# A change to a kernel

A Trainium2 kernel in Tile for eight cores. Each change is traced through the code before it is run; then its result is given, and at the end why.

## The reference

~~~python
import numpy as np
import jax
import jax.numpy as jnp
def _softmax(x, axis=-1):
    return jax.nn.softmax(x, axis=axis)
def _gelu(x):
    return jax.nn.gelu(x, approximate=True)
def _silu(x):
    return jax.nn.silu(x)
def _sigmoid(x):
    return jax.nn.sigmoid(x)
def _layernorm(x, axis=-1, eps=1e-05):
    m = jnp.mean(x, axis=axis, keepdims=True)
    v = jnp.var(x, axis=axis, keepdims=True)
    return (x - m) / jnp.sqrt(v + eps)
def _scatter_add(tgt, idx, src, axis=0):
    return tgt.at[idx].add(src)
def _segment_sum(src, seg, n):
    return jax.ops.segment_sum(src, seg, n)
kernel_name = 'mk_xattn_ffn_d1_seqx_r4_6b7252'
def setup_float32(seed: int=0):
    np.random.seed(seed)
    _w = jnp.asarray
    def _rec_inputs():
        import jax
        import jax.numpy as jnp
        _rk = jax.random.key(0)
        x = -0.000125 + 0.9999 * jax.random.normal(jax.random.fold_in(_rk, 1), (2, 512, 1024), jnp.float32)
        _lenS = 512 - jax.random.randint(jax.random.fold_in(_rk, 7), (2,), 0, max(1, 512 // 4) + 1, jnp.int32)
        _lenS2 = 1024 - jax.random.randint(jax.random.fold_in(_rk, 8), (2,), 0, max(1, 1024 // 4) + 1, jnp.int32)
        _ctx_4096P = jax.random.normal(jax.random.fold_in(_rk, 11), (2, 16, 1024), jnp.float32)
        _ctx_4096c = jax.random.dirichlet(jax.random.fold_in(_rk, 511), 0.3 * jnp.ones((16,), jnp.float32), (2, 1024))
        _ctx_4096t = jnp.einsum('bsk,bkd->bsd', _ctx_4096c, _ctx_4096P)
        _ctx_4096t = _ctx_4096t * jax.lax.rsqrt(jnp.mean(jnp.square(_ctx_4096t)) + 1e-12) * 0.953939
        ctx_4096 = -5.72187e-05 + 0.999849 * (_ctx_4096t + 0.3 * jax.random.normal(jax.random.fold_in(_rk, 611), (2, 1024, 1024), jnp.float32))
        return (x, ctx_4096)
    x, ctx_4096 = _rec_inputs()
    def _L0_xattn_setup():
        import jax, jax.numpy as jnp
        import numpy as np
        QMIN = 0.0
        QMAX = 255.0
        def fake_quant(x, scale, zp):
            s = scale.reshape(())
            z = zp.reshape(())
            q = jnp.clip(jnp.round(x / s + z), QMIN, QMAX)
            return (q - z) * s
        key = jax.random.key(0)
        k1, k2 = jax.random.split(key)
        B, M, K, N = (4, 512, 1024, 1024)
        x1 = jax.random.normal(k1, (B, M, K), dtype=jnp.float32)
        x2 = jax.random.normal(k2, (B, K, N), dtype=jnp.float32)
        x1_scale = jnp.full((1,), 8.0 / 255.0, dtype=jnp.float32)
        x1_zp = jnp.full((1,), 128.0, dtype=jnp.float32)
        x2_scale = jnp.full((1,), 8.0 / 255.0, dtype=jnp.float32)
        x2_zp = jnp.full((1,), 128.0, dtype=jnp.float32)
        return {'x1': x1, 'x2': x2, 'x1_scale': x1_scale, 'x1_zp': x1_zp, 'x2_scale': x2_scale, 'x2_zp': x2_zp}
    _L0_xattn_all = _L0_xattn_setup()
    _L0_xattn_in = {k: v for k, v in _L0_xattn_all.items() if k in ('x1_scale', 'x1_zp', 'x2_scale', 'x2_zp')}
    del _L0_xattn_all
    def _L0_ffn_setup():
        import jax, jax.numpy as jnp
        import numpy as np
        B, S, D_IN, D_OUT = (2, 512, 1024, 1024)
        E, K, R = (8, 2, 16)
        SCALING = 32.0 / 16.0
        key = jax.random.key(0)
        ks = jax.random.split(key, 6)
        x = jax.random.normal(ks[0], (B, S, D_IN), dtype=jnp.float32)
        gate_w = jax.random.normal(ks[1], (E, D_IN), dtype=jnp.float32) * 0.02
        base_w = jax.random.normal(ks[2], (D_OUT, D_IN), dtype=jnp.float32) * 0.02
        base_b = jax.random.normal(ks[3], (D_OUT,), dtype=jnp.float32) * 0.02
        lora_A = jax.random.normal(ks[4], (E, R, D_IN), dtype=jnp.float32) * 0.02
        lora_B = jax.random.normal(ks[5], (E, D_OUT, R), dtype=jnp.float32) * 0.02
        return {'x': x, 'gate_w': gate_w, 'base_w': base_w, 'base_b': base_b, 'lora_A': lora_A, 'lora_B': lora_B}
    _L0_ffn_all = _L0_ffn_setup()
    _L0_ffn_in = {k: v for k, v in _L0_ffn_all.items() if k in ('gate_w', 'base_w', 'base_b', 'lora_A', 'lora_B')}
    del _L0_ffn_all
    return {'x': x, 'ctx_4096': ctx_4096, 'L0_xattn_x1_scale': _L0_xattn_in['x1_scale'], 'L0_xattn_x1_zp': _L0_xattn_in['x1_zp'], 'L0_xattn_x2_scale': _L0_xattn_in['x2_scale'], 'L0_xattn_x2_zp': _L0_xattn_in['x2_zp'], 'L0_ffn_gate_w': _L0_ffn_in['gate_w'], 'L0_ffn_base_w': _L0_ffn_in['base_w'], 'L0_ffn_base_b': _L0_ffn_in['base_b'], 'L0_ffn_lora_A': _L0_ffn_in['lora_A'], 'L0_ffn_lora_B': _L0_ffn_in['lora_B']}
def reference_float32(x, ctx_4096, L0_xattn_x1_scale, L0_xattn_x1_zp, L0_xattn_x2_scale, L0_xattn_x2_zp, L0_ffn_gate_w, L0_ffn_base_w, L0_ffn_base_b, L0_ffn_lora_A, L0_ffn_lora_B):
    import jax
    import jax.numpy as jnp
    def _L0_xattn_ref(x1, x2, x1_scale, x1_zp, x2_scale, x2_zp):
        import jax, jax.numpy as jnp
        import numpy as np
        QMIN = 0.0
        QMAX = 255.0
        def fake_quant(x, scale, zp):
            s = scale.reshape(())
            z = zp.reshape(())
            q = jnp.clip(jnp.round(x / s + z), QMIN, QMAX)
            return (q - z) * s
        q1 = fake_quant(x1, x1_scale, x1_zp)
        q2 = fake_quant(x2, x2_scale, x2_zp)
        return jnp.matmul(q1, q2)
    def _L0_ffn_ref(x, gate_w, base_w, base_b, lora_A, lora_B):
        import jax, jax.numpy as jnp
        import numpy as np
        B, S, D_IN, D_OUT = (2, 512, 1024, 1024)
        E, K, R = (8, 2, 16)
        SCALING = 32.0 / 16.0
        gate_logits = jnp.einsum('bsd,ed->bse', x, gate_w)
        weights, selected = jax.lax.top_k(gate_logits, K)
        weights = jax.nn.softmax(weights.astype(jnp.float32), axis=2).astype(x.dtype)
        result = jnp.einsum('bsd,od->bso', x, base_w) + base_b
        w_full = jnp.sum(jax.nn.one_hot(selected, E, dtype=x.dtype) * weights[..., None], axis=2)
        low = jnp.einsum('bsd,erd->ebsr', x, lora_A)
        lora_out = jnp.einsum('ebsr,eor,bse->bso', low, lora_B, w_full)
        result = result + SCALING * lora_out
        return result
    x = x + _L0_xattn_ref(_layernorm(x, axis=-1), ctx_4096, L0_xattn_x1_scale, L0_xattn_x1_zp, L0_xattn_x2_scale, L0_xattn_x2_zp)
    x = x + _L0_ffn_ref(_layernorm(x, axis=-1), L0_ffn_gate_w, L0_ffn_base_w, L0_ffn_base_b, L0_ffn_lora_A, L0_ffn_lora_B)
    return x
_drawn_inputs = setup_float32
def setup_float32(seed=0):
    import zlib
    import numpy as np
    out = dict(_drawn_inputs(seed))
    spreads = {}
    factors = {'L0_ffn_gate_w': 8.0, 'L0_ffn_base_b': 64.0, 'L0_ffn_lora_A': 8.0, 'L0_ffn_lora_B': 8.0}
    for name, (base, spread) in spreads.items():
        noise = np.random.default_rng([zlib.crc32(name.encode()), seed]).standard_normal(out[name].shape)
        drawn = base * np.exp(spread * noise) if base else spread * noise
        out[name] = jnp.asarray(drawn.astype(out[name].dtype))
    for name, factor in factors.items():
        out[name] = (out[name] * factor).astype(out[name].dtype)
    return out
def setup_inputs():
    return {k: jnp.asarray(v).astype(jnp.bfloat16) for k, v in setup_float32(0).items()}
def reference(**inputs):
    out = reference_float32(**{k: v.astype(jnp.float32) for k, v in inputs.items()})
    return jax.tree.map(lambda v: v.astype(jnp.bfloat16), out)
~~~

## The kernel

This version passes the check below.

~~~python
from concourse import bass, mybir
from concourse.libnrt import PhysicalAddress, get_dma_mask_from_physical, logical_to_physical_core_id
from concourse.masks import make_identity
F32 = mybir.dt.float32
BF16 = mybir.dt.bfloat16
F16 = mybir.dt.float16
ALU = mybir.AluOpType
AF = mybir.ActivationFunctionType
ET = mybir.EngineType
P = 128
D = 1024
E = 8
R = 16
EPS = 1e-5
OFF = 1024.0
HALF = 512
Q = 256
AG = R + 1
QR = 32
def input_shard_spec():
    return {
        "x": ("core_a", ("core_b", "hbm"), None),
        "ctx_4096": ("core_a", None, None),
        "L0_ffn_lora_A": (("core_a", "core_b", "hbm"), None, None),
        "L0_ffn_gate_w": (("core_a", "core_b", "hbm"), None),
    }
def _phys(logical, arm):
    return logical_to_physical_core_id(logical % 128, arm.node_id_4, trn_type="TRN2")
def kernel(tc, ins, outs):
    nc = tc.nc
    out = outs[0][:, :, :].flatten_outer_dims()
    x = ins["x"][:, :, :].flatten_outer_dims()
    ctx = ins["ctx_4096"][:, :, :].flatten_outer_dims()
    W = ins["L0_ffn_base_w"][:, :]
    Bv = ins["L0_ffn_base_b"]
    A = ins["L0_ffn_lora_A"][:, :, :]
    LB, G = ins["L0_ffn_lora_B"][:, :, :], ins["L0_ffn_gate_w"][:, :]
    sc = [ins[f"L0_xattn_{n}"] for n in ("x1_scale", "x1_zp", "x2_scale", "x2_zp")]
    v, s, g, pe, sy = nc.vector, nc.scalar, nc.gpsimd, nc.tensor, nc.sync
    with (
        tc.sbuf_pool(name="const", bufs=1) as cp,
        tc.sbuf_pool(name="work", bufs=1) as wp,
        tc.psum_pool(name="pst", bufs=3) as pst,
        tc.psum_pool(name="psm", bufs=1) as psm,
    ):
        def col(nm, n=1, dt=F32):
            return cp.tile([P, n], dt, name=nm)
        eva = wp.tile([P, 8, 9, AG], BF16, name="eva")
        ev = [wp.tile([P, 8, 8 if q else 9, QR], BF16, name=f"ev{q}") for q in range(4)]
        res = [wp.tile([P, 8, Q], BF16, name=f"res{q}") for q in range(4)]
        mine = [wp.tile([P, Q], BF16, name=f"mine{q}") for q in range(4)]
        scal = col("scal", 4, BF16)
        idh = cp.tile([P, P], F16, name="idh")
        def load_scal(eng, i):
            eng.dma_start(scal[:, i : i + 1], sc[i][:].rearrange("(a b) -> a b", b=1).broadcast_to([P, 1]))
        with tc.manual_schedule():
            for i in (2, 3):
                load_scal(g, i)
            make_identity(nc, idh[:])
        with (
            tc.manual_schedule(),
            tc.collective(
                replica_groups=[list(range(8))],
                shared_outs=[t[:] for t in [eva] + ev + res],
                sems=15,
            ) as cc,
        ):
            nhalf = col("nhalf")
            v.memset(nhalf[:], -0.5)
            xt = wp.tile([P, D], BF16, name="xt")
            cv = ctx.rearrange("(h p j) n -> p h j n", h=2, j=4)
            ct = [wp.tile([P, 2, D], BF16, name=f"ct{c}") for c in range(4)]
            wa = wp.tile([QR + AG, D], BF16, name="wa")
            ws = wp.tile([3 * QR, D], BF16, name="ws")
            bvt = wp.tile([2, D], BF16, name="bvt")
            lbt = wp.tile([64, E, 256], BF16, name="lbt")
            def load_ctx(eng, j):
                eng.dma_start(ct[j // 2][:, j % 2], cv[:, j // 4, j % 4, :])
            sy.dma_start(xt[:, 0:HALF], x[:, 0:HALF])
            s.dma_start(xt[:, HALF:], x[:, HALF:])
            load_scal(s, 0)
            load_ctx(sy, 0)
            load_scal(s, 1)
            load_ctx(sy, 1)
            load_ctx(sy, 2)
            pid = nc.sync.partition_id()
            Wv = W.rearrange("(q r i) d -> q r i d", q=4, i=QR)
            sy.dma_start(wa[0:QR], Wv[0:1, bass.ds(pid, 1)].rearrange("q r i d -> q (r i) d"))
            load_ctx(sy, 3)
            onesm = cp.tile([P, P], BF16, name="onesm")
            v.memset(onesm[:], 1.0)
            warm = col("warm")
            s.activation(warm[:], nhalf[:], AF.Sigmoid)
            s.dma_start(wa[QR : QR + R, :], A.rearrange("e r d -> (e r) d"))
            s.dma_start(wa[QR + R :, :], G)
            for j in range(4, 8):
                load_ctx(sy, j)
            sy.dma_start(lbt[:], LB.rearrange("e (p j) r -> p e (j r)", j=16))
            sy.dma_start(ws[:], Wv[1:4, bass.ds(pid, 1)].rearrange("q r i d -> q (r i) d"))
            sy.dma_start(bvt[:], Bv[:].rearrange("(a b) -> a b", a=1).broadcast_to([2, D]))
            zt = cp.tile([P, HALF], BF16, name="zt")
            v.memset(zt[:], 0.0)
            onesc = col("onesc", 1, F16)
            v.memset(onesc[:], 1.0)
            onesr = cp.tile([2, P], BF16, name="onesr")
            v.memset(onesr[:], 1.0)
            idb = cp.tile([P, P], BF16, name="idb")
            dummy = psm.tile([P, HALF], F32, name="o1")
            def keep_warm(n):
                for _ in range(n):
                    pe.matmul(dummy[:], zt[:, 0:P], zt[:], start=True, stop=True)
            keep_warm(13)
            st1 = cp.tile([P, 2, 6], F32, name="st1")
            for h in range(2):
                v.bn_stats(st1[:, h, :], xt[:, h * HALF : (h + 1) * HALF])
            mv1 = col("mv1", 2)
            v.bn_aggr(mv1[:], st1[:])
            rstd1 = col("rstd1")
            ve1 = col("ve1")
            v.tensor_scalar(ve1[:], mv1[:, 1:2], EPS, None, op0=ALU.add)
            g.tensor_tensor(rstd1[:], ve1[:], nhalf[:], op=ALU.pow)
            v.tensor_copy(idb[:], idh[:])
            nm1 = col("nm1")
            v.tensor_scalar(nm1[:], mv1[:, 0:1], -1.0, None, op0=ALU.mult)
            rs = col("rs", 4)
            zo = col("zo", 4)
            def prep(i):
                v.reciprocal(rs[:, i : i + 1], scal[:, i : i + 1])
                v.tensor_scalar(zo[:, i + 1 : i + 2], scal[:, i + 1 : i + 2], OFF, None, op0=ALU.add)
            prep(0)
            prep(2)
            nz1 = col("nz1")
            rs1, z1o, rs2, z2o = rs[:, 0:1], zo[:, 1:2], rs[:, 2:3], zo[:, 3:4]
            q2 = [wp.tile([P, 2, D], F16, name=f"q2_{c}") for c in range(4)]
            def p1(eng, b, lo=0, hi=D):
                o_, i_ = q2[b // 2][:, b % 2, lo:hi], ct[b // 2][:, b % 2, lo:hi]
                if eng is s:
                    s.activation(o_, i_, AF.Identity, scale=rs2, bias=z2o)
                else:
                    eng.tensor_scalar(o_, i_, rs2, z2o, op0=ALU.mult, op1=ALU.add)
            y = [psm.tile([P, HALF], F32, name=f"y{h}") for h in range(2)]
            q1 = wp.tile([P, D], F16, name="q1")
            q1T = wp.tile([P, 2, 4, P], F16, name="q1T")
            def p2(b, lo=0, hi=D):
                o_ = q2[b // 2][:, b % 2, lo:hi]
                v.tensor_scalar(o_, o_, OFF, OFF + 255.0, op0=ALU.max, op1=ALU.min)
            def mm1(b, hs=(0, 1)):
                for h in hs:
                    pe.matmul(
                        y[h][:],
                        q1T[:, b // 4, b % 4, :],
                        q2[b // 2][:, b % 2, h * HALF : (h + 1) * HALF],
                        start=False,
                        stop=b == 7,
                    )
            a1 = col("a1")
            v.tensor_mul(a1[:], rstd1[:], rs1)
            nb1 = col("nb1")
            rcs = col("rcs")
            v.tensor_mul(rcs[:], rs1, rs2)
            v.tensor_scalar(nb1[:], nm1[:], a1[:], z1o, op0=ALU.mult, op1=ALU.add)
            L = cp.tile([P, P], BF16, name="L")
            v.tensor_scalar(L[:], idb[:], rcs[:], None, op0=ALU.mult)
            p1(s, 0)
            p1(g, 1)
            sha = wp.tile([P, 9, QR + AG], BF16, name="sha")
            shw = wp.tile([P, 3, 8, QR], BF16, name="shw")
            tpa = pst.tile([P, 8, QR + AG + 1], BF16, name="tp")
            for k in range(8):
                pe.transpose(tpa[:, k, 0 : QR + AG], wa[:, k * P : (k + 1) * P], idb[0 : QR + AG, 0 : QR + AG])
            smt = psm.tile([P, HALF], F32, name="sm")
            lg = smt[:, P : P + E * AG].rearrange("p (e r) -> p e r", r=AG)
            rsum = smt[:, HALF - 1 :]
            wsum = smt[:, 272 : 272 + QR + AG]
            s.copy(sha[:, 0:8], tpa[:, :, 0 : QR + AG])
            tpq = [pst.tile([P, 4, P], F16, name="tp") for _ in range(2)]
            def quant(eng, h):
                sl = slice(h * HALF, (h + 1) * HALF)
                eng.tensor_scalar(q1[:, sl], xt[:, sl], a1[:], nb1[:], op0=ALU.mult, op1=ALU.add)
            def clamp(h):
                sl = slice(h * HALF, (h + 1) * HALF)
                v.tensor_scalar(q1[:, sl], q1[:, sl], OFF, OFF + 255.0, op0=ALU.max, op1=ALU.min)
                for j in range(4):
                    pe.transpose(tpq[h][:, j, :], q1[:, bass.ds(h * HALF + j, P, step=4)], idh[:])
            quant(v, 0)
            quant(g, 1)
            nz2o = col("nz2o")
            v.tensor_scalar(nz2o[:], z2o, -1.0, None, op0=ALU.mult)
            clamp(0)
            cs = col("cs")
            v.tensor_mul(cs[:], scal[:, 0:1], scal[:, 2:3])
            mrx = col("mrx")
            v.tensor_mul(mrx[:], mv1[:, 0:1], rcs[:])
            ncz = col("ncz")
            v.tensor_mul(ncz[:], nz2o[:], cs[:])
            for h in range(2):
                sl = slice(h * HALF, (h + 1) * HALF)
                pe.matmul(y[h][:], L[:], xt[:, sl], start=True, stop=False)
            p2(0)
            for lo, hi in ((0, 1), (1, 4)):
                v.tensor_scalar(q1T[:, 0, lo:hi], tpq[0][:, lo:hi], z1o, None, op0=ALU.subtract)
            mm1(0)
            for k in range(8):
                pe.matmul(wsum, onesm[:], sha[:, k], start=k == 0, stop=k == 7)
            p1(s, 2)
            s.copy(sha[:, 8], wsum)
            p1(g, 3)
            p2(1)
            mm1(1)
            clamp(1)
            v.tensor_scalar(nz1[:], z1o, -1.0, None, op0=ALU.mult)
            p2(2)
            mm1(2)
            p2(3)
            mm1(3)
            p1(s, 4, 0, HALF)
            s.activation(q1T[:, 1], tpq[1][:], AF.Identity, bias=nz1[:])
            def share(i, dst, src):
                inc = cc.remote_dma_broadcast_einops(
                    dst, src, remote_sem=cc.sems[i], repeat="R p k q -> S p R k q"
                )
                cc.wait_inc(cc.sems[i], inc, acquire=[dst])
            share(0, eva[:], sha[:, :, QR:])
            p1(g, 4, HALF + Q, D)
            p1(g, 5, HALF, D)
            p1(g, 6, 0, HALF)
            p1(g, 7, HALF + Q, D)
            p1(v, 4, HALF, HALF + Q)
            for k in range(8):
                pe.matmul(rsum, q1T[:, k // 4, k % 4, :], onesc[:], start=k == 0, stop=k == 7)
            p1(v, 5, 0, HALF)
            p2(4)
            mm1(4)
            hib = col("hib", 1, BF16)
            s.copy(hib[:], rcs[:])
            hif = col("hif")
            s.copy(hif[:], hib[:])
            ecs = col("ecs")
            s.activation(ecs[:], rcs[:], AF.Square, scale=(EPS * D) ** 0.5)
            lof = col("lof")
            s.activation(lof[:], hif[:], AF.Identity, scale=-1.0, bias=rcs[:])
            p1(s, 7, HALF, HALF + Q)
            p2(5)
            mm1(5)
            p1(v, 6, HALF, D)
            L2 = cp.tile([P, P], BF16, name="L2")
            s.activation(L2[:], idb[:], AF.Identity, scale=lof[:])
            p2(6)
            mm1(6)
            p1(v, 7, 0, HALF)
            for h in (1, 0):
                p2(7, h * HALF, (h + 1) * HALF)
                mm1(7, (h,))
            ctr = col("ctr")
            v.tensor_scalar(ctr[:], rsum, nz2o[:], mrx[:], op0=ALU.mult, op1=ALU.subtract)
            corr = col("corr")
            v.tensor_mul(corr[:], rsum, ncz[:])
            R2 = cp.tile([2, P], BF16, name="R2")
            v.tensor_scalar(R2[:], onesr[:], lof[0:2], None, op0=ALU.mult)
            v.tensor_scalar(R2[0:1], onesr[0:1], hif[0:1], None, op0=ALU.mult)
            tpw = psm.tile([P, 8, 3, QR], BF16, name="o1")
            for k in range(8):
                pe.transpose(
                    tpw[:, k].rearrange("p c q -> p (c q)"), ws[:, k * P : (k + 1) * P], idb[0 : 3 * QR, 0 : 3 * QR]
                )
            lb2 = wp.tile([64, 16, E, R], BF16, name="lb2")
            def put_lb2(eng, lo, hi):
                (s.copy if eng is s else eng.tensor_copy)(
                    lb2[:, :, lo:hi].rearrange("p j e r -> p e j r"),
                    lbt[:, lo:hi].rearrange("p e (j r) -> p e j r", r=R),
                )
            share(1, ev[0][:], sha[:, :, 0:QR])
            put_lb2(g, 0, 8)
            xr = wp.tile([P, D], BF16, name="xr")
            ss = col("ss", 2)
            s.activation(xr[:, HALF:], y[1][:], AF.Identity, bias=ctr[:], accum_out=ss[:, 1:2])
            v.tensor_scalar(xr[:, 0:HALF], y[0][:], ctr[:], None, op0=ALU.add, op1=ALU.add, accum_out=ss[:, 0:1])
            v.tensor_copy(shw[:, 0], tpw[:, :, 0])
            share(2, ev[1][:], shw[:, 0])
            junk = wp.tile([P, D], BF16, name="junk")
            vv = col("vv", 2)
            for h in (1, 0):
                sl = slice(h * HALF, (h + 1) * HALF)
                s.activation(junk[:, sl], xr[:, sl], AF.Square, accum_out=vv[:, h : h + 1])
            xrT = wp.tile([P, 8, P], BF16, name="xrT")
            def turn(h):
                tpx = pst.tile([P, 4, P], BF16, name="tp")
                for k in range(4):
                    pe.transpose(tpx[:, k, :], xr[:, (h * 4 + k) * P : (h * 4 + k + 1) * P], idb[:])
                v.tensor_copy(xrT[:, h * 4 : h * 4 + 4], tpx[:])
            turn(1)
            nmean = col("nmean")
            v.tensor_scalar(nmean[:], ss[:, 0:1], ss[:, 1:2], -1.0 / D, op0=ALU.add, op1=ALU.mult)
            turn(0)
            dmean = cp.tile([P, P], BF16, name="dmean")
            v.tensor_scalar(dmean[:], idb[:], nmean[:], None, op0=ALU.mult)
            v.tensor_copy(shw[:, 1:], tpw[:, :, 1:].rearrange("p k c q -> p c k q"))
            m2 = col("m2")
            g.tensor_mul(m2[:], nmean[:], nmean[:])
            g.tensor_scalar(m2[:], m2[:], -1.0 * D, ecs[:], op0=ALU.mult, op1=ALU.add)
            rr = col("rr")
            vs = col("vs")
            g.tensor_add(m2[:], m2[:], vv[:, 1:2])
            g.tensor_add(vs[:], vv[:, 0:1], m2[:])
            g.tensor_tensor(rr[:], vs[:], nhalf[:], op=ALU.pow)
            rstd = col("rstd")
            g.tensor_scalar(rstd[:], rr[:], 32.0, 0.0, op0=ALU.mult, op1=ALU.add)
            def add_rest(h):
                sl = slice(h * HALF, (h + 1) * HALF)
                pe.matmul(y[h][:], L2[:], xt[:, sl], start=False, stop=True, skip_group_check=True)
                pe.matmul(y[h][:], R2[:], bvt[:, sl], start=False, stop=True, skip_group_check=True)
            add_rest(0)
            x2b = wp.tile([P, D], F32, name="x2b")
            def put_x2b(h):
                s.activation(x2b[:, h * HALF : (h + 1) * HALF], y[h][:], AF.Identity, scale=cs[:], bias=corr[:])
            put_x2b(0)
            for q in (2, 3):
                share(q + 1, ev[q][:], shw[:, q - 1])
            for i, k in enumerate((4, 5, 6, 7, 0, 1, 2, 3)):
                pe.matmul(lg, xrT[:, k, :], eva[:, :, k, :], start=i == 0, stop=False)
            pe.matmul(lg, dmean[:], eva[:, :, 8, :], start=False, stop=True)
            mbs = cp.tile([P, P], BF16, name="mbs")
            mb = psm.tile([P, P], F32, name="o1")
            pe.matmul(mb[:], onesm[:], dmean[:], start=True, stop=True)
            s.copy(mbs[:], mb[:])
            BT = wp.tile([P, D], BF16, name="BT")
            def put_BT(h):
                BTv = BT[:, h * HALF : (h + 1) * HALF].rearrange("q (p j) -> q j p", j=16)
                s.copy(BTv, tpb[:, :, h * 32 : (h + 1) * 32])
            o = [psm.tile([P, Q], F32, name=nm) for nm in ("o0", "o1", "y0", "y1")]
            xnT = wp.tile([P, 8, P], BF16, name="xnT")
            def mm2(q, ks=range(8)):
                for k in ks:
                    pe.matmul(o[q][:], (xnT if q else xrT)[:, k, :], ev[q][:, :, k, :], start=k == 0, stop=False)
                if not q and ks[-1] == 7:
                    pe.matmul(o[q][:], dmean[:], ev[q][:, :, 8, :], start=False, stop=False)
            top = col("top", 8)
            v.max(top[:], lg[:, :, R])
            dl = col("dl", E)
            v.tensor_scalar(dl[:], lg[:, :, R], top[:, 1:2], None, op0=ALU.subtract)
            z = col("z", E)
            v.scalar_tensor_tensor(z[:], lg[:, :, R], top[:, 0:1], dl[:], op0=ALU.subtract, op1=ALU.add)
            tpb = pst.tile([P, 16, 64], BF16, name="tp")
            for j in range(16):
                pe.transpose(tpb[:, j, :], lb2[:, j].rearrange("p e r -> p (e r)"), idb[0:64, 0:64])
            mm2(0, range(5))
            sg = col("sg", E)
            s.activation(sg[:], z[:], AF.Sigmoid, scale=rstd[:])
            put_BT(0)
            put_BT(1)
            wm = col("wm", E)
            v.tensor_scalar(wm[:], dl[:], 0.0, 2.0, op0=ALU.is_ge, op1=ALU.mult)
            lowm = cp.tile([P, E, R], F32, name="lowm")
            v.tensor_mul(lowm[:], lg[:, :, 0:R], wm[:].unsqueeze(2).broadcast_to([P, E, R]))
            wl = cp.tile([P, E, R], BF16, name="wl")
            v.tensor_mul(wl[:], lowm[:], sg[:].unsqueeze(2).broadcast_to([P, E, R]))
            tpl = pst.tile([P, P], BF16, name="tp")
            pe.transpose(tpl[:], wl[:].rearrange("p e r -> p (e r)"), idb[:])
            wlT = cp.tile([P, P], BF16, name="wlT")
            v.tensor_copy(wlT[:], tpl[:])
            def centre(eng, h):
                sl = slice(h * 4, h * 4 + 4)
                eng.tensor_tensor(xnT[:, sl], xrT[:, sl], mbs[:].unsqueeze(1).broadcast_to([P, 4, P]), op=ALU.add)
            centre(g, 1)
            centre(v, 0)
            def finish(q):
                cl = slice(q * Q, (q + 1) * Q)
                pe.matmul(o[q][:], wlT[:], BT[:, cl], start=False, stop=True)
                v.scalar_tensor_tensor(mine[q][:], o[q][:], rstd[:], x2b[:, cl], op0=ALU.mult, op1=ALU.add)
            mm2(0, range(5, 8))
            finish(0)
            add_rest(1)
            put_x2b(1)
            for q in (1, 2, 3):
                mm2(q)
                finish(q)
            def sem(q, r):
                if r >= 4:
                    return cc.sems[5 + q]
                if q < 2 and r == 1:
                    return cc.sems[13 + q]
                return cc.sems[9 + q]
            outv = out.rearrange("(r p) f -> p r f", p=P)
            for arm in tc.SwitchCoreId([ET.Pool, ET.SP]):
                me = arm.logical % 8
                base = arm.logical - me
                if me:
                    dst = _phys(base, arm)
                    mask = get_dma_mask_from_physical(arm.pa.phys, dst)
                    pa = PhysicalAddress.from_phys(dst)
                    for q in range(4):
                        cc.remote_dma(
                            res[q][:, me, :],
                            mine[q][:],
                            remote_sem=sem(q, me),
                            pid=pa.pnc,
                            routing_id=pa.rid,
                            dma_engine_mask=mask,
                        )
                else:
                    bits = [0] + [
                        get_dma_mask_from_physical(_phys(base + r, arm), arm.pa.phys).bit_count()
                        for r in range(1, 8)
                    ]
                    def store(eng, q, lo, hi):
                        src = res[q][:, lo:hi] if lo else mine[q][:].unsqueeze(1)
                        if lo:
                            cc.wait_inc(sem(q, lo), sum(bits[lo:hi]), acquire=[src])
                        eng.dma_start(outv[:, lo:hi, q * Q : (q + 1) * Q], src)
                    for eng, q, lo, hi in (
                        (sy, 0, 0, 1),
                        (g, 0, 1, 2),
                        (sy, 1, 0, 1),
                        (g, 1, 1, 2),
                        (sy, 2, 0, 1),
                        (sy, 0, 2, 4),
                        (sy, 0, 4, 8),
                        (sy, 3, 0, 1),
                        (sy, 1, 2, 4),
                        (sy, 1, 4, 8),
                        (sy, 2, 1, 4),
                        (sy, 2, 4, 8),
                        (sy, 3, 1, 4),
                        (sy, 3, 4, 8),
                    ):
                        store(eng, q, lo, hi)
~~~

## The check

Each version is built for the chip and then run in the instruction-level simulator with its race detector on. The run must end, and the outputs must be finite and agree with the reference within bounds. A version can fail by a data race, a semaphore race, a deadlock, NaN or inf, wrong values, a read of memory that it has not written, or a refusal by the build. The simulator fills memory that was never written with NaN and refuses most reads of bytes that still belong to an earlier tile. Tile gives a tile its slot at its first write; tiles of one tag take their slots in the order in which the code first writes them, while other ready work may be reordered; a deadlock over slots is found when the kernel is built. The race detector takes semaphore waits and drains, with what follows from them, as order. Queue order serves between TensorE's matmuls and transposes, except in the row-tile case below; on another engine it does not order a compute instruction's write after an earlier compute instruction's read, whatever the distance. It also counts as data races, when nothing orders them, two engines on one PSUM bank and 32-partition quadrant, reads included; two matmuls from different row tiles of one tiling mode into one bank and quadrant; and two Pool instructions in which different Q7 cores both read or both write the same 16 partitions, the cores being counted from each operand's start partition. A wait on an engine's compute instruction covers its earlier compute instructions. Most reads of SBUF or PSUM bytes last written under another tensor's name are refused, padding included.

## Change 1, to the kernel above

~~~diff
--- before.py
+++ after.py
@@ -67,12 +67,17 @@
         ):
             nhalf = col("nhalf")
             v.memset(nhalf[:], -0.5)
+            zt = cp.tile([P, HALF], BF16, name="zt")
+            v.memset(zt[:], 0.0)
+            R2 = cp.tile([P, P], BF16, name="R2")
+            v.memset(R2[:], 0.0)
+            bvt = wp.tile([P, D], BF16, name="bvt")
+            v.memset(bvt[:], 0.0)
             xt = wp.tile([P, D], BF16, name="xt")
             cv = ctx.rearrange("(h p j) n -> p h j n", h=2, j=4)
             ct = [wp.tile([P, 2, D], BF16, name=f"ct{c}") for c in range(4)]
             wa = wp.tile([QR + AG, D], BF16, name="wa")
             ws = wp.tile([3 * QR, D], BF16, name="ws")
-            bvt = wp.tile([2, D], BF16, name="bvt")
             lbt = wp.tile([64, E, 256], BF16, name="lbt")
             def load_ctx(eng, j):
                 eng.dma_start(ct[j // 2][:, j % 2], cv[:, j // 4, j % 4, :])
@@ -97,9 +102,7 @@
                 load_ctx(sy, j)
             sy.dma_start(lbt[:], LB.rearrange("e (p j) r -> p e (j r)", j=16))
             sy.dma_start(ws[:], Wv[1:4, bass.ds(pid, 1)].rearrange("q r i d -> q (r i) d"))
-            sy.dma_start(bvt[:], Bv[:].rearrange("(a b) -> a b", a=1).broadcast_to([2, D]))
-            zt = cp.tile([P, HALF], BF16, name="zt")
-            v.memset(zt[:], 0.0)
+            sy.dma_start(bvt[0:2], Bv[:].rearrange("(a b) -> a b", a=1).broadcast_to([2, D]))
             onesc = col("onesc", 1, F16)
             v.memset(onesc[:], 1.0)
             onesr = cp.tile([2, P], BF16, name="onesr")
@@ -236,7 +239,7 @@
             hif = col("hif")
             s.copy(hif[:], hib[:])
             ecs = col("ecs")
-            s.activation(ecs[:], rcs[:], AF.Square, scale=(EPS * D) ** 0.5)
+            s.activation(ecs[:], rcs[:], AF.Square, scale=0.5 * EPS**0.5)
             lof = col("lof")
             s.activation(lof[:], hif[:], AF.Identity, scale=-1.0, bias=rcs[:])
             p1(s, 7, HALF, HALF + Q)
@@ -255,9 +258,7 @@
             v.tensor_scalar(ctr[:], rsum, nz2o[:], mrx[:], op0=ALU.mult, op1=ALU.subtract)
             corr = col("corr")
             v.tensor_mul(corr[:], rsum, ncz[:])
-            R2 = cp.tile([2, P], BF16, name="R2")
-            v.tensor_scalar(R2[:], onesr[:], lof[0:2], None, op0=ALU.mult)
-            v.tensor_scalar(R2[0:1], onesr[0:1], hif[0:1], None, op0=ALU.mult)
+            v.tensor_scalar(R2[0:2], onesr[:], lof[0:2], None, op0=ALU.mult)
             tpw = psm.tile([P, 8, 3, QR], BF16, name="o1")
             for k in range(8):
                 pe.transpose(
@@ -276,12 +277,14 @@
             s.activation(xr[:, HALF:], y[1][:], AF.Identity, bias=ctr[:], accum_out=ss[:, 1:2])
             v.tensor_scalar(xr[:, 0:HALF], y[0][:], ctr[:], None, op0=ALU.add, op1=ALU.add, accum_out=ss[:, 0:1])
             v.tensor_copy(shw[:, 0], tpw[:, :, 0])
+            nmean = col("nmean")
+            v.tensor_scalar(nmean[:], ss[:, 0:1], ss[:, 1:2], -1.0 / D, op0=ALU.add, op1=ALU.mult)
             share(2, ev[1][:], shw[:, 0])
             junk = wp.tile([P, D], BF16, name="junk")
             vv = col("vv", 2)
             for h in (1, 0):
                 sl = slice(h * HALF, (h + 1) * HALF)
-                s.activation(junk[:, sl], xr[:, sl], AF.Square, accum_out=vv[:, h : h + 1])
+                s.activation(junk[:, sl], xr[:, sl], AF.Square, scale=0.5 * D**-0.5, accum_out=vv[:, h : h + 1])
             xrT = wp.tile([P, 8, P], BF16, name="xrT")
             def turn(h):
                 tpx = pst.tile([P, 4, P], BF16, name="tp")
@@ -289,22 +292,21 @@
                     pe.transpose(tpx[:, k, :], xr[:, (h * 4 + k) * P : (h * 4 + k + 1) * P], idb[:])
                 v.tensor_copy(xrT[:, h * 4 : h * 4 + 4], tpx[:])
             turn(1)
-            nmean = col("nmean")
-            v.tensor_scalar(nmean[:], ss[:, 0:1], ss[:, 1:2], -1.0 / D, op0=ALU.add, op1=ALU.mult)
             turn(0)
+            v.tensor_scalar(R2[0:1], onesr[0:1], hif[0:1], None, op0=ALU.mult)
             dmean = cp.tile([P, P], BF16, name="dmean")
             v.tensor_scalar(dmean[:], idb[:], nmean[:], None, op0=ALU.mult)
             v.tensor_copy(shw[:, 1:], tpw[:, :, 1:].rearrange("p k c q -> p c k q"))
             m2 = col("m2")
             g.tensor_mul(m2[:], nmean[:], nmean[:])
-            g.tensor_scalar(m2[:], m2[:], -1.0 * D, ecs[:], op0=ALU.mult, op1=ALU.add)
-            rr = col("rr")
+            g.tensor_scalar(m2[:], m2[:], -0.25, ecs[:], op0=ALU.mult, op1=ALU.add)
+            rstd = col("rstd")
+            rstd2 = col("rstd2")
             vs = col("vs")
             g.tensor_add(m2[:], m2[:], vv[:, 1:2])
             g.tensor_add(vs[:], vv[:, 0:1], m2[:])
-            g.tensor_tensor(rr[:], vs[:], nhalf[:], op=ALU.pow)
-            rstd = col("rstd")
-            g.tensor_scalar(rstd[:], rr[:], 32.0, 0.0, op0=ALU.mult, op1=ALU.add)
+            g.tensor_tensor(rstd2[:], vs[:], nhalf[:], op=ALU.pow)
+            g.tensor_scalar(rstd[:], rstd2[:], 0.5, 0.0, op0=ALU.mult, op1=ALU.add)
             def add_rest(h):
                 sl = slice(h * HALF, (h + 1) * HALF)
                 pe.matmul(y[h][:], L2[:], xt[:, sl], start=False, stop=True, skip_group_check=True)
@@ -336,22 +338,24 @@
                     pe.matmul(o[q][:], dmean[:], ev[q][:, :, 8, :], start=False, stop=False)
             top = col("top", 8)
             v.max(top[:], lg[:, :, R])
-            dl = col("dl", E)
-            v.tensor_scalar(dl[:], lg[:, :, R], top[:, 1:2], None, op0=ALU.subtract)
-            z = col("z", E)
-            v.scalar_tensor_tensor(z[:], lg[:, :, R], top[:, 0:1], dl[:], op0=ALU.subtract, op1=ALU.add)
+            gl = col("gl", E)
+            v.tensor_copy(gl[:], lg[:, :, R])
+            nmid = col("nmid")
+            v.tensor_scalar(nmid[:], top[:, 0:1], top[:, 1:2], -0.5, op0=ALU.add, op1=ALU.mult)
+            wm = col("wm", E)
+            v.tensor_scalar(wm[:], gl[:], top[:, 1:2], 2.0, op0=ALU.is_ge, op1=ALU.mult)
+            nmr = col("nmr")
+            v.tensor_mul(nmr[:], nmid[:], rstd2[:])
+            lowm = cp.tile([P, E, R], F32, name="lowm")
+            v.tensor_mul(lowm[:], lg[:, :, 0:R], wm[:].unsqueeze(2).broadcast_to([P, E, R]))
             tpb = pst.tile([P, 16, 64], BF16, name="tp")
             for j in range(16):
                 pe.transpose(tpb[:, j, :], lb2[:, j].rearrange("p e r -> p (e r)"), idb[0:64, 0:64])
             mm2(0, range(5))
             sg = col("sg", E)
-            s.activation(sg[:], z[:], AF.Sigmoid, scale=rstd[:])
+            s.activation(sg[:], gl[:], AF.Sigmoid, scale=rstd2[:], bias=nmr[:])
             put_BT(0)
             put_BT(1)
-            wm = col("wm", E)
-            v.tensor_scalar(wm[:], dl[:], 0.0, 2.0, op0=ALU.is_ge, op1=ALU.mult)
-            lowm = cp.tile([P, E, R], F32, name="lowm")
-            v.tensor_mul(lowm[:], lg[:, :, 0:R], wm[:].unsqueeze(2).broadcast_to([P, E, R]))
             wl = cp.tile([P, E, R], BF16, name="wl")
             v.tensor_mul(wl[:], lowm[:], sg[:].unsqueeze(2).broadcast_to([P, E, R]))
             tpl = pst.tile([P, P], BF16, name="tp")
@@ -411,13 +415,13 @@
                         (sy, 0, 0, 1),
                         (g, 0, 1, 2),
                         (sy, 1, 0, 1),
+                        (sy, 0, 2, 4),
+                        (sy, 0, 4, 8),
                         (g, 1, 1, 2),
                         (sy, 2, 0, 1),
-                        (sy, 0, 2, 4),
-                        (sy, 0, 4, 8),
-                        (sy, 3, 0, 1),
                         (sy, 1, 2, 4),
                         (sy, 1, 4, 8),
+                        (sy, 3, 0, 1),
                         (sy, 2, 1, 4),
                         (sy, 2, 4, 8),
                         (sy, 3, 1, 4),
~~~

### Trace

1. The diff, hunk by hunk.
 - Hunk 1: `zt` moves to the front; `R2` becomes [P, P] and `bvt` [P, D], both zeroed on VectorE.
 - Hunk 2: the bias DMA targets `bvt[0:2]`; the old `zt` site goes.
 - Hunk 3: the scale of `ecs` becomes `0.5 * EPS**0.5`.
 - Hunk 4: the `R2` tile creation leaves its old site, and only the `lof` write to `R2[0:2]` remains there.
 - Hunk 5: `nmean` moves ahead of `share(2, ...)`; the `Square` into `vv` gains a scale.
 - Hunk 6: the `hif` write to `R2[0:1]` moves after `turn(0)`; `rr` becomes `rstd2`, and `rstd` becomes half of it.
 - Hunk 7: `dl` and `z` are replaced by `gl`, `nmid` and `nmr`; `wm` and `lowm` move up.
 - Hunk 8: the store list is reordered. Semaphores and PSUM tags keep their indices.

2. Are all bytes of the widened bias matmul written? `pe.matmul(y[h][:], R2[:], bvt[:, sl], ...)` now contracts over 128 partitions. `v.memset(R2[:], 0.0)` and `v.memset(bvt[:], 0.0)` cover rows 0 to 127, under the same tile names. The DMA then fills rows 0 and 1 of `bvt` with b. Row 1 of `R2` ends as lof and row 0 as hif; rows 2 to 127 are zero times zero. The sum is (hif + lof)·b, as before. No unwritten byte is read.

3. Can the memset of `bvt` land after the DMA? It is issued before `sy.dma_start(bvt[0:2], ...)` in program order, and the overlap is a tracked write after write on one tile, so the DMA waits for VectorE. The memset waits on nothing. The SP queue reaches that DMA after `ws`. No cycle.

4. Does moving `R2[0:1]` break the order of the two writes or reach the matmul too late? Order in code: memset, `R2[0:2]` from `lof[0:2]`, then after `turn(0)` the row-0 write from `hif[0:1]`. The first reader is `add_rest(0)`, called after the definition that follows the row-0 write. `hif` and `lof` come from ScalarE much earlier. VectorE order on one tile is a tracked dependency. The inputs `onesr[0:1]` and `hif[0:1]` start in partition 0, so no quadrant mismatch arises.

5. Does the new K=128 matmul collide in PSUM? `L2` with `xt` already contracts over 128 rows into `y[h]`; the bias matmul now occupies the same full-array position, where before it had two rows. TensorE queue order serves between them. Both keep `start=False`, so they accumulate on bits set by the `L[:]` matmul with `start=True` on the same bank.

6. Is the variance scaled consistently? `y` is held in units of 1/cs, so the normaliser wanted is (var + EPS·rcs²)^-0.5.
 - `vv[h]` = Σ(0.5·xr/32)² = 0.25/1024 · Σxr², so the two halves sum to 0.25·mean(xr²). The `scale` applies before the function, as the Trainium skill's ScalarE page gives it: func(scale·in + bias).
 - `ecs` = (0.5·EPS^0.5·rcs)² = 0.25·EPS·rcs².
 - `m2` = -0.25·nmean² + ecs.
 - `vs` = 0.25·(var + EPS·rcs²), and the power -0.5 gives `rstd2` = 2·rstd.
 - `rstd` = 0.5·rstd2.
 The old path gave 32·(1024·(...))^-0.5, the same number. With scale near 8/255, rcs is near 1016 and `ecs` near 2.6, so nothing underflows, and a positive base reaches the power.

7. Does `nmean` still have its inputs at the earlier place? It reads `ss[:, 0:1]` (VectorE accumulator) and `ss[:, 1:2]` (ScalarE accumulator); both are written by the instructions printed just above the copy into `shw[:, 0]`. The ScalarE one depends on `y[1]` and `ctr`, both earlier. VectorE waiting here cannot block ScalarE: the activation needs nothing later on VectorE. Later readers are `dmean` and the Pool `m2`.

8. Is the gate the same? Old: z = (l − t0) + (l − t1), sigmoid(rstd·z). New: `nmid` = −0.5·(t0 + t1), `nmr` = nmid·rstd2 = −rstd·(t0 + t1), and the activation gives sigmoid(2·rstd·l − rstd·(t0 + t1)). Identical. For l = t0 it is sigmoid(rstd·(t0 − t1)), the two-way softmax weight; for l = t1, its complement. All are fp32, so the rounding difference is far under bf16 output precision.

9. Does the mask still select two experts? `wm` = (gl >= top[:, 1:2])·2. `gl` is an fp32 copy of the same PSUM fp32 words that `v.max` read, so the second-largest compares equal to itself. `lowm` uses `wm`, now defined just above. Two for SCALING is kept. The names `dl`, `z` and `rr` have no remaining reader; `finish` uses `rstd` still.

10. Legality of the new operands: `v.tensor_copy(gl[:], lg[:, :, R])` has one PSUM input, and `lowm` has one PSUM input and one SBUF input, within the PSUM page's limit of one PSUM tensor. `nmr` has two SBUF inputs, both starting at partition 0. The sigmoid takes `rstd2[:]` and `nmr[:]` as [P, 1] fp32 pointers, a form that `p1` uses with `rs2` and `z2o`.

11. Does VectorE waiting for `rstd2` in `nmr` close a cycle? `rstd2` on Pool needs `nmean` (VectorE, earlier), `ecs` and `vv` (ScalarE, earlier in its queue). Pool's earlier work includes `put_lb2(g, 0, 8)`, needing only `lbt`. None of those waits on a VectorE instruction after `nmr`; `centre(g, 1)` comes later on Pool. No cycle, only possible delay. `lowm` earlier reads bank "sm" while TensorE runs on "tp" and "o0"; the last write to `lg` is the `dmean` matmul, which it waits for.

12. PSUM slots: the first writes under "tp" stay tpa, tpq[0], tpq[1], turn(1), turn(0), tpb, tpl, and "o1" stays dummy, tpw, mb, o[1]. `tpb` is third after `tpq[1]`, whose reader is done. Moving VectorE reads of `lg` forward does not hold any tag that another tile needs, as "sm" has one tile. Unchanged chain.

13. Stores: the new list has 14 entries. q0 and q1 each have (0,1), (1,2), (2,4), (4,8); q2 and q3 each (0,1), (1,4), (4,8). Rows 0 to 7 are covered once each. `sem(0,2)` is sems[9] with bits[2]+bits[3], `sem(0,4)` is sems[5], `sem(1,1)` is sems[14], `sem(2,1)` is sems[11] with three senders. Each is waited once with its full sum. Can waiting for q0 before `mine[2]` is stored hang? Senders 1 to 7 send q 0 to 3 without waiting for core 0's stores, so every wait is met eventually.

14. Space: `R2` and `bvt` already reserved their bytes on every partition, by the language's allocation rule, so widening costs nothing. The columns change by a net of a few bytes. No sum is needed.

15. Weighing: the riskiest new access is the 128-row read of `R2` and `bvt`, closed by the two front memsets and the tracked row writes. The scaling chain closes exactly through `rstd2` = 2·rstd. The new wait of VectorE on Pool has no return edge. The reordered stores only delay. No fault was found, so a pass is forecast.

Verdict before the run: it passes the check (chance of passing: 91 in 100).

### Result

The version passed the check.

## Why change 1 passed

A near version gave wrong values:

~~~text
AssertionError: relative error 4.372584e-02 > 2e-2
assert 0.04372584099786952 < 0.02
~~~

From that version to this one:

~~~diff
--- before.py
+++ after.py
@@ -68,4 +68,10 @@
             nhalf = col("nhalf")
             v.memset(nhalf[:], -0.5)
+            zt = cp.tile([P, HALF], BF16, name="zt")
+            v.memset(zt[:], 0.0)
+            R2 = cp.tile([P, P], BF16, name="R2")
+            v.memset(R2[:], 0.0)
+            bvt = wp.tile([P, D], BF16, name="bvt")
+            v.memset(bvt[:], 0.0)
             xt = wp.tile([P, D], BF16, name="xt")
             cv = ctx.rearrange("(h p j) n -> p h j n", h=2, j=4)
@@ -73,5 +79,4 @@
             wa = wp.tile([QR + AG, D], BF16, name="wa")
             ws = wp.tile([3 * QR, D], BF16, name="ws")
-            bvt = wp.tile([P, D], BF16, name="bvt")
             lbt = wp.tile([64, E, 256], BF16, name="lbt")
             def load_ctx(eng, j):
@@ -99,9 +104,4 @@
             sy.dma_start(ws[:], Wv[1:4, bass.ds(pid, 1)].rearrange("q r i d -> q (r i) d"))
             sy.dma_start(bvt[0:2], Bv[:].rearrange("(a b) -> a b", a=1).broadcast_to([2, D]))
-            v.memset(bvt[:], 0.0)
-            R2 = cp.tile([P, P], BF16, name="R2")
-            v.memset(R2[:], 0.0)
-            zt = cp.tile([P, HALF], BF16, name="zt")
-            v.memset(zt[:], 0.0)
             onesc = col("onesc", 1, F16)
             v.memset(onesc[:], 1.0)
~~~

The bias matmul now contracts over 128 partitions, so every row of `bvt` and `R2` must hold finite data, with the bias only in rows 0 and 1. The easiest place to break this is the order of the two writers of `bvt`: the memset over all rows and `sy.dma_start(bvt[0:2], ...)`. Tile orders overlapping writes by the order in which the code writes them. Here `v.memset(bvt[:], 0.0)` comes first, so the DMA waits for it and b survives.

The near version has `v.memset(bvt[:], 0.0)` after the DMA. Tile then orders the memset last, without a race, and rows 0 and 1 become zero. `pe.matmul(y[h][:], R2[:], bvt[:, sl], ...)` then adds nothing, and the output lacks `L0_ffn_base_b`: finite, and wrong by relative error 4.372584e-02 against 2e-2. The message names no tensor, but the only other differences are where `bvt` is created and where `zt` and `R2` are created and zeroed, all still before their first use.

The `R2` writes keep their order too: zeros, then lof into rows 0 and 1, then hif over row 0. The gate and variance rescaling is exact algebra: `rstd2` is twice `rstd`, so sigmoid(rstd2·l + nmr) equals the old sigmoid(rstd·z).

On a chip. No chip run of this version is shown, and a pass in the simulator leaves that open.

The trace in hindsight. The forecast was right. Step 3 decided it: the memset of `bvt` precedes the DMA in code order, and the overlap is a tracked write after write. The near version's run shows what that order prevents. Step 4 closes the same question for `R2`.

Step 5 is right that TensorE queue order serves between the two matmuls: the operands of both now span all 128 partitions, so both use the full array and the exception across row tiles does not arise.

Step 12 is right that `tpb` is third after `tpq[1]`: the order is tpq[1], turn(1), turn(0), tpb, and with `bufs=3` `tpb` reuses the slot of `tpq[1]`, so the conclusion holds.

To carry over. When an operand is widened and padded with zeros, check that the zeroing stands before the write of the real rows in code order: Tile keeps that order without complaint, so a late memset erases the data silently.
